# Wider gathered aggregation in passes 4 to 6, with part of the low-half split of p moved to the vector engine

A Trainium2 kernel in raw Bass, reviewed for correctness before it was run.

## The reference

~~~python
import numpy as np
import jax
import jax.numpy as jnp
def _softmax(x, axis=-1):
    return jax.nn.softmax(x, axis=axis)
def _gelu(x):
    return jax.nn.gelu(x, approximate=True)
def _silu(x):
    return jax.nn.silu(x)
def _sigmoid(x):
    return jax.nn.sigmoid(x)
def _layernorm(x, axis=-1, eps=1e-05):
    m = jnp.mean(x, axis=axis, keepdims=True)
    v = jnp.var(x, axis=axis, keepdims=True)
    return (x - m) / jnp.sqrt(v + eps)
def _scatter_add(tgt, idx, src, axis=0):
    return tgt.at[idx].add(src)
def _segment_sum(src, seg, n):
    return jax.ops.segment_sum(src, seg, n)
kernel_name = 'mk_xattn_seq_d2_seqx_r4_074207'
def setup_inputs(seed: int=0):
    np.random.seed(seed)
    _w = jnp.asarray
    def _rec_inputs():
        import jax
        import jax.numpy as jnp
        _rk = jax.random.key(seed)
        x = 0.0002279 + 0.9999 * jax.random.normal(jax.random.fold_in(_rk, 1), (2, 512, 1024), jnp.float32)
        _lenS = 512 - jax.random.randint(jax.random.fold_in(_rk, 7), (2,), 0, max(1, 512 // 4) + 1, jnp.int32)
        _lenS2 = 1024 - jax.random.randint(jax.random.fold_in(_rk, 8), (2,), 0, max(1, 1024 // 4) + 1, jnp.int32)
        _ctx_4096P = jax.random.normal(jax.random.fold_in(_rk, 11), (2, 16, 1024), jnp.float32)
        _ctx_4096c = jax.random.dirichlet(jax.random.fold_in(_rk, 511), 0.3 * jnp.ones((16,), jnp.float32), (2, 1024))
        _ctx_4096t = jnp.einsum('bsk,bkd->bsd', _ctx_4096c, _ctx_4096P)
        _ctx_4096t = _ctx_4096t * jax.lax.rsqrt(jnp.mean(jnp.square(_ctx_4096t)) + 1e-12) * 0.953939
        ctx_4096 = -0.000702761 + 1.00443 * (_ctx_4096t + 0.3 * jax.random.normal(jax.random.fold_in(_rk, 611), (2, 1024, 1024), jnp.float32))
        fside_BxSxS_0 = -0.000132966 + 0.0502041 * jax.random.normal(jax.random.fold_in(_rk, 12), (2, 512, 512), jnp.float32)
        return (x, ctx_4096, fside_BxSxS_0)
    x, ctx_4096, fside_BxSxS_0 = _rec_inputs()
    def _L0_xattn_setup():
        import jax, jax.numpy as jnp
        import numpy as np
        K = 8
        NUM_BLOCKS = 4
        SLOPE = 0.01
        def _lrelu(x):
            return jnp.where(x >= 0, x, SLOPE * x)
        def _knn_indices(xyz, k):
            sq = jnp.sum(xyz * xyz, axis=1)
            d2 = sq[:, :, None] + sq[:, None, :] - 2.0 * jnp.einsum('bdn,bdm->bnm', xyz, xyz)
            _, idx = jax.lax.top_k(-d2, k)
            return idx
        def _group_point(p, idx_t):
            return jnp.take_along_axis(p[:, :, None, :], idx_t, axis=3)
        key = jax.random.key(seed)
        k1, k2, k3, k4 = jax.random.split(key, 4)
        b, n, d = (4, 1024, 64)
        xyz = jax.random.normal(k1, (b, 3, n), dtype=jnp.float32)
        points = jax.random.normal(k2, (b, d, n), dtype=jnp.float32)
        w_center = jax.random.normal(k3, (NUM_BLOCKS, d, d), dtype=jnp.float32) * 0.05
        w_neighbor = jax.random.normal(k4, (NUM_BLOCKS, d, d), dtype=jnp.float32) * 0.05
        return {'xyz': xyz, 'points': points, 'w_center': w_center, 'w_neighbor': w_neighbor}
    _L0_xattn_all = _L0_xattn_setup()
    _L0_xattn_in = {k: v for k, v in _L0_xattn_all.items() if k in ()}
    del _L0_xattn_all
    def _L1_xattn_setup():
        import jax, jax.numpy as jnp
        import numpy as np
        B, N, C, K = (8, 1024, 64, 30)
        EPS_BN = 1e-05
        TINY = 1e-20
        def _knn(p, k):
            xx = jnp.sum(p * p, axis=1)
            pd = 2.0 * jnp.einsum('bdn,bdm->bnm', p, p) - xx[:, :, None] - xx[:, None, :]
            return jax.lax.top_k(pd, k)[1]
        def _bn(h, g, b):
            mu = jnp.mean(h, axis=(0, 1, 2), keepdims=True)
            var = jnp.var(h, axis=(0, 1, 2), keepdims=True)
            return (h - mu) * jax.lax.rsqrt(var + EPS_BN) * g + b
        def _forward(x_loc, x, W1, g1, b1, W2, g2, b2, W3, g3, b3, k):
            Bsz = x.shape[0]
            idx = _knn(x_loc, k)
            bidx = jnp.arange(Bsz)[:, None, None]
            pts = x_loc.transpose(0, 2, 1)
            rel = pts[bidx, idx] - pts[:, :, None, :]
            xr, yr, zr = (rel[..., 0], rel[..., 1], rel[..., 2])
            sxy2 = xr * xr + yr * yr
            r2 = sxy2 + zr * zr
            rho = jnp.sqrt(jnp.maximum(r2, TINY))
            sxy = jnp.sqrt(jnp.maximum(sxy2, TINY))
            deg_r = r2 < TINY
            deg_p = sxy2 < TINY
            theta = jnp.arctan2(jnp.where(deg_r, 0.0, zr), jnp.where(deg_r, 1.0, sxy))
            phi = jnp.arctan2(jnp.where(deg_p, 0.0, yr), jnp.where(deg_p, 1.0, xr))
            sph = jnp.stack([rho, theta, phi], axis=-1)
            feat = jnp.concatenate([sph, sph - jnp.mean(sph, axis=-1, keepdims=True)], axis=-1)
            lrelu = lambda h: jax.nn.leaky_relu(h, 0.2)
            h = lrelu(_bn(feat @ W1.T, g1, b1))
            h = lrelu(_bn(h @ W2.T, g2, b2))
            h = lrelu(_bn(h @ W3.T, g3, b3))
            att = jax.nn.softmax(h[..., 0], axis=-1)
            xk = x.transpose(0, 2, 1)[bidx, idx]
            agg = jnp.einsum('bnkc,bnk->bnc', xk, att)
            return x + agg.transpose(0, 2, 1)
        key = jax.random.key(seed)
        ks = jax.random.split(key, 12)
        return {'x_loc': jax.random.normal(ks[0], (B, 3, N), jnp.float32), 'x': jax.random.normal(ks[1], (B, C, N), jnp.float32), 'W1': jax.random.normal(ks[2], (6, 6), jnp.float32) * 0.4, 'g1': 1.0 + 0.1 * jax.random.normal(ks[3], (6,), jnp.float32), 'b1': 0.1 * jax.random.normal(ks[4], (6,), jnp.float32), 'W2': jax.random.normal(ks[5], (3, 6), jnp.float32) * 0.4, 'g2': 1.0 + 0.1 * jax.random.normal(ks[6], (3,), jnp.float32), 'b2': 0.1 * jax.random.normal(ks[7], (3,), jnp.float32), 'W3': jax.random.normal(ks[8], (1, 3), jnp.float32) * 0.4, 'g3': 1.0 + 0.1 * jax.random.normal(ks[9], (1,), jnp.float32), 'b3': 0.1 * jax.random.normal(ks[10], (1,), jnp.float32), 'k': K}
    _L1_xattn_all = _L1_xattn_setup()
    _L1_xattn_in = {k: v for k, v in _L1_xattn_all.items() if k in ('W1', 'g1', 'b1', 'W2', 'g2', 'b2', 'W3', 'g3', 'b3')}
    del _L1_xattn_all
    return {'x': x, 'ctx_4096': ctx_4096, 'fside_BxSxS_0': fside_BxSxS_0, 'L1_xattn_W1': _L1_xattn_in['W1'], 'L1_xattn_g1': _L1_xattn_in['g1'], 'L1_xattn_b1': _L1_xattn_in['b1'], 'L1_xattn_W2': _L1_xattn_in['W2'], 'L1_xattn_g2': _L1_xattn_in['g2'], 'L1_xattn_b2': _L1_xattn_in['b2'], 'L1_xattn_W3': _L1_xattn_in['W3'], 'L1_xattn_g3': _L1_xattn_in['g3'], 'L1_xattn_b3': _L1_xattn_in['b3']}
def reference(x, ctx_4096, fside_BxSxS_0, L1_xattn_W1, L1_xattn_g1, L1_xattn_b1, L1_xattn_W2, L1_xattn_g2, L1_xattn_b2, L1_xattn_W3, L1_xattn_g3, L1_xattn_b3):
    import jax
    import jax.numpy as jnp
    def _L0_xattn_ref(xyz, points, w_center, w_neighbor):
        import jax, jax.numpy as jnp
        import numpy as np
        K = 8
        NUM_BLOCKS = 4
        SLOPE = 0.01
        def _lrelu(x):
            return jnp.where(x >= 0, x, SLOPE * x)
        def _knn_indices(xyz, k):
            sq = jnp.sum(xyz * xyz, axis=1)
            d2 = sq[:, :, None] + sq[:, None, :] - 2.0 * jnp.einsum('bdn,bdm->bnm', xyz, xyz)
            _, idx = jax.lax.top_k(-d2, k)
            return idx
        def _group_point(p, idx_t):
            return jnp.take_along_axis(p[:, :, None, :], idx_t, axis=3)
        idx = _knn_indices(xyz, K)
        idx_t = jnp.transpose(idx, (0, 2, 1))[:, None, :, :]
        for i in range(NUM_BLOCKS):
            shortcut = points
            p = _lrelu(points)
            g = _group_point(p, idx_t)
            c = jnp.einsum('oi,bin->bon', w_center[i], p)
            gn = jnp.einsum('oi,bikn->bokn', w_neighbor[i], g)
            points = (c + gn.sum(axis=2)) / (K + 1.0) + shortcut
        return points
    def _L1_xattn_ref(x_loc, x, W1, g1, b1, W2, g2, b2, W3, g3, b3, k):
        import jax, jax.numpy as jnp
        import numpy as np
        B, N, C, K = (8, 1024, 64, 30)
        EPS_BN = 1e-05
        TINY = 1e-20
        def _knn(p, k):
            xx = jnp.sum(p * p, axis=1)
            pd = 2.0 * jnp.einsum('bdn,bdm->bnm', p, p) - xx[:, :, None] - xx[:, None, :]
            return jax.lax.top_k(pd, k)[1]
        def _bn(h, g, b):
            mu = jnp.mean(h, axis=(0, 1, 2), keepdims=True)
            var = jnp.var(h, axis=(0, 1, 2), keepdims=True)
            return (h - mu) * jax.lax.rsqrt(var + EPS_BN) * g + b
        def _forward(x_loc, x, W1, g1, b1, W2, g2, b2, W3, g3, b3, k):
            Bsz = x.shape[0]
            idx = _knn(x_loc, k)
            bidx = jnp.arange(Bsz)[:, None, None]
            pts = x_loc.transpose(0, 2, 1)
            rel = pts[bidx, idx] - pts[:, :, None, :]
            xr, yr, zr = (rel[..., 0], rel[..., 1], rel[..., 2])
            sxy2 = xr * xr + yr * yr
            r2 = sxy2 + zr * zr
            rho = jnp.sqrt(jnp.maximum(r2, TINY))
            sxy = jnp.sqrt(jnp.maximum(sxy2, TINY))
            deg_r = r2 < TINY
            deg_p = sxy2 < TINY
            theta = jnp.arctan2(jnp.where(deg_r, 0.0, zr), jnp.where(deg_r, 1.0, sxy))
            phi = jnp.arctan2(jnp.where(deg_p, 0.0, yr), jnp.where(deg_p, 1.0, xr))
            sph = jnp.stack([rho, theta, phi], axis=-1)
            feat = jnp.concatenate([sph, sph - jnp.mean(sph, axis=-1, keepdims=True)], axis=-1)
            lrelu = lambda h: jax.nn.leaky_relu(h, 0.2)
            h = lrelu(_bn(feat @ W1.T, g1, b1))
            h = lrelu(_bn(h @ W2.T, g2, b2))
            h = lrelu(_bn(h @ W3.T, g3, b3))
            att = jax.nn.softmax(h[..., 0], axis=-1)
            xk = x.transpose(0, 2, 1)[bidx, idx]
            agg = jnp.einsum('bnkc,bnk->bnc', xk, att)
            return x + agg.transpose(0, 2, 1)
        return _forward(x_loc, x, W1, g1, b1, W2, g2, b2, W3, g3, b3, k)
    x = _L0_xattn_ref(ctx_4096, x, fside_BxSxS_0, fside_BxSxS_0)
    x = _L1_xattn_ref(ctx_4096, x, L1_xattn_W1, L1_xattn_g1, L1_xattn_b1, L1_xattn_W2, L1_xattn_g2, L1_xattn_b2, L1_xattn_W3, L1_xattn_g3, L1_xattn_b3, 30)
    return x
_drawn_inputs = setup_inputs
def setup_inputs(seed=0):
    import zlib
    import numpy as np
    out = dict(_drawn_inputs(seed))
    spreads = {}
    factors = {}
    for name, (base, spread) in spreads.items():
        noise = np.random.default_rng([zlib.crc32(name.encode()), seed]).standard_normal(out[name].shape)
        drawn = base * np.exp(spread * noise) if base else spread * noise
        out[name] = jnp.asarray(drawn.astype(out[name].dtype))
    for name, factor in factors.items():
        out[name] = (out[name] * factor).astype(out[name].dtype)
    return out
~~~

## The kernel before

This version passed the check below.

Parts that the change does not touch are left out, as marked.

~~~python
from contextlib import ExitStack
import numpy as np
import concourse.bass as bass
from concourse import mybir
F32 = mybir.dt.float32
F32R = mybir.dt.float32r
BF16 = mybir.dt.bfloat16
U32 = mybir.dt.uint32
ALU = mybir.AluOpType
ACT = mybir.ActivationFunctionType
AX_X = mybir.AxisListType.X
P = 128
HALF = 512
K0 = 8
K1 = 30
KP = 32
BLOCKS = 4
SLOPE0 = 0.01
SLOPE1 = 0.2
EPS_BN = 1e-5
TINY = 1e-20
REMOVED = -1.0e38
PI = float(np.pi)
def build(nc, x, ctx, fside, W1, g1, b1, W2, g2, b2, W3, g3, b3, out):
    B, N, C = x.shape
    D = ctx.shape[1]
    CT = C // P
    KT = D // P
    NT = N // P
    TILES = B * NT
    NH = N // HALF
    AB = N // P
    CH = 4
    CHUNKS = TILES // CH
    ITS = B * BLOCKS
    GN = 8
    NG = P // GN
    NS = 6
    U = TILES * K1
    CUTS = (HALF, HALF, HALF, 704)
    PIECES = [((t * P, CUTS[t], 0), (CUTS[t], N, 1)) if t < 4 else ((min(t, 6) * P, N, 1),) for t in range(NT)]
    TURN_IN = {2: {(0, KT - 1): 1}, NT: {}}
    def pieces_done(T):
        return (T // NT) * sum(len(q) for q in PIECES) + sum(len(q) for q in PIECES[:T % NT + 1])
    MIRROR = [[r for r in (range(t + 1, 4), range(max(4, t + 1), NT)) if len(r)] for t in range(NT)]
    def mirrors_done(T):
        return (T // NT) * sum(len(q) for q in MIRROR) + sum(len(q) for q in MIRROR[:T % NT + 1])
    with ExitStack() as st:
        def sb(name, shape, dt):
            return st.enter_context(nc.sbuf_tensor(name, shape, dt))
        def sem(name):
            return st.enter_context(nc.semaphore(name))
        with nc.sbuf_tensor("p_first", [P, KT, N], F32) as p_first:
            pass
        pts_h = sb("pts_h", [P, KT, N], F32R)
        with nc.sbuf_tensor("p_second", [P, KT, N], F32) as p_second:
# ... lines 57 to 59 left out
        with nc.sbuf_tensor("scores0", [P, NT, N], F32) as scores0:
# ... lines 61 to 63 left out
        X = sb("X", [P, B, NT, C], F32)
        with nc.sbuf_tensor("w_raw", [P, 2, CT, C], F32) as w_raw:
# ... lines 66 to 89 left out
        p_d = [nc.dram_tensor(f"p_rows{i}", [N, C], F32, kind="Internal").ap() for i in range(B)]
        a_rows = nc.dram_tensor("a_rows", [CHUNKS, P, P], BF16, kind="Internal").ap()
        bank = [st.enter_context(nc.psum_tensor(f"bank{i}", [P, HALF], F32)) for i in range(6)]
        two = st.enter_context(nc.psum_tensor("bank67", [P, 2, HALF], F32))
# ... lines 94 to 97 left out
        SC = 4
# ... lines 99 to 104 left out
        diag_g = scratch[:, (SC + 1) * N:(SC + 2) * N]
        p_h, p_l = pts_h[:, :, 0:HALF], pts_l[:, :, 0:HALF]
        q_h, q_l = pts_h[:, :, HALF:N], pts_l[:, :, HALF:N]
        NB = 6
        KH = K1 // 2
# ... lines 110 to 120 left out
        l_tmp = scratch[:, 4864:4992]
        aT = more[:, 2, 0:HALF].bitcast(BF16).rearrange("p (n y) -> p n y", y=2)
        rT = scratch[:, 0:512].bitcast(BF16).rearrange("p (n y) -> p n y", y=2)
        att_q = more[:, 0:2, :].rearrange("p s n -> p (s n)").bitcast(BF16) \
            .rearrange("p (n i y) -> p n i y", i=4, y=2)
        GP = 2 * GN
        oa = [scratch[:, 512 + 1024 * i:1536 + 1024 * i].bitcast(BF16).rearrange("p (n a) -> p n a", n=GP)
              for i in range(2)]
        mv = [scratch[:, 2560 + 1024 * i:3584 + 1024 * i].bitcast(BF16)
              .rearrange("p (n i r) -> p n i r", n=GP, i=4) for i in range(2)]
        eq = [scratch[:, 5280 + 256 * i:5536 + 256 * i].bitcast(BF16).rearrange("p (n r) -> p n r", n=GP)
              for i in range(2)]
        iota_a = scratch[:, 4992:5056].bitcast(BF16)
        iota_k = scratch[:, 5056:5072].bitcast(BF16)
        att_flat = [nbr[i][:].rearrange("p m n -> p (m n)") for i in range(2)]
        att_T = [a.rearrange("p (h r t n) -> p h r t n", h=2, r=AB, t=CH) for a in att_flat]
        xT = [(p_h, p_l), (q_h, q_l)]
        AHEAD = 6
        def parts(n):
            m = n % NT
            if n < AHEAD:
                a = x_flat[:, 4 * N + n * HALF:4 * N + (n + 1) * HALF]
                return a, x_flat[:, 7 * N + n % 2 * HALF:7 * N + (n % 2 + 1) * HALF], a
            return p_first[:, m, 0:HALF], p_second[:, m, 0:HALF], p_second[:, m, 0:HALF]
        SUMS = {3: ((0,), (1,)), 4: ((0, 1),), 5: ((0, 1),), 6: ((0, 1),), 7: ((0,), (1,))}
        G_FIRST = min(SUMS)
        sums = [more[:, 3 - i // 2, i % 2 * HALF:(i % 2 + 1) * HALF] for i in range(4)]
        def gathered(it):
            return len(SUMS.get(it, ()))
        def tiles_gathered(it):
            return sum(gathered(i) for i in range(it))
        def landed(it, e, n):
            of = SUMS[it][e]
            i = of[n % len(of)]
            return i, sum(K0 // len(t) for q in SUMS if q < it for t in SUMS[q] if i in t) + n // len(of) + 1
        def own_landed(it, e):
            i = SUMS[it][e][0]
            return i, sum(t[0] == i for q in SUMS if q <= it for t in SUMS[q])
        def joined(it, e):
            return sum(len(t) > 1 for q in SUMS if q < it for t in SUMS[q]) + sum(len(t) > 1 for t in SUMS[it][:e + 1])
        def slots(a, n=1):
            return scratch[:, a * U:(a + n) * U]
        tmp = two[:, :, 0:U]
        def pair(a):
            return slots(a, 2).rearrange("p (h n) -> p h n", h=2)
        def bn_col(a, n):
            return bank[7][:, U + a:U + a + n]
        s_w = [sem(f"w{i}_loaded") for i in range(2)]
        s_stage = [sem(f"stage_loaded{i}") for i in range(KT)]
        s_prm = sem("params_loaded")
        s_const = sem("consts_ready")
        s_wh = sem("w_high_ready")
        s_wl = sem("w_low_ready")
        s_ph = sem("pts_high_ready")
        s_pl0 = sem("pts0_low_ready")
        s_pl1 = sem("pts1_low_ready")
        s_turn = sem("gram_block_turned")
        s_tc = sem("gram_block_mirrored")
        s_sq = sem("squares_ready")
        s_sqmm = sem("squares_used")
        s_nsq = sem("sq_half_ready")
        s_kdone = sem("pts_tile_used")
        s_g = sem("gram_ready")
        s_gc = sem("gram_copied")
        s_v = sem("scores_ready")
        s_v0 = sem("first_scores_ready")
        s_add = [sem(f"squares_added{i}") for i in range(2)]
        s_top = sem("topk_step")
        s_near = sem("nearest_removed")
        s_sel = sem("selection_done")
        s_adj = sem("adj_ready")
        s_diag = sem("adj_diagonal_ready")
        s_adjT = sem("adj_transposed")
        s_nbr = sem("nbr_ready")
        s_dg = sem("gram_diagonal_ready")
        s_x = [sem(f"x_loaded{i}") for i in range(4)]
        s_p32 = sem("p_ready")
        s_pr = sem("p_halves_ready")
        s_p0 = sem("p_high_ready")
        s_p1 = sem("p_low_ready")
        s_wm = sem("wp_done")
        s_qh = sem("q_high_ready")
        s_ql = sem("q_low_ready")
        s_m = sem("agg_done")
        s_pd = [sem(f"p_rows_stored{i}") for i in range(NT)]
        s_sum = [sem(f"rows_landed{i}") for i in range(4)]
        s_own = [sem(f"own_rows_copied{i}") for i in range(4)]
        s_join = sem("sums_joined")
        s_gt = sem("gathered_q_turned")
        s_gqh = sem("gathered_q_high_ready")
        s_gql = sem("gathered_q_low_ready")
        s_xu = sem("x_updated")
        s_link = sem("dve_link")
        s_af = sem("a_index_ready")
        s_aT = sem("a_index_transposed")
        s_ar = sem("a_row_ready")
        s_arow = sem("a_rows_stored")
        s_bc = [sem(f"a_broadcast{i}") for i in range(NB)]
        s_oh = sem("onehot_ready")
        s_ohs = sem("second_onehot_ready")
        s_dist = sem("index_distance_ready")
        s_look = sem("lookup_done")
# ... lines 223 to 246 left out
        MLP = {e: n + 1 for n, e in enumerate(
            ("sqrt", "atan", "bn1s", "bn1a", "bn2s", "bn2a", "bn3s", "bn3a", "exp"))}
        DONE = {"sqrt": 1, "atan": 2, "bn1s": 3, "bn1a": 9, "bn2s": 10, "bn2a": 13, "bn3s": 14, "bn3a": 15,
                "exp": 16}
        STEPS = 3 * (KP // 8) - 1
        FIRST_STEPS = [(0, n) for n in range(8)] + [(T, n + 8 - 8 * T) for n in range(3) for T in (0, 1)] + [(1, 3), (1, 4)]
# ... lines 253 to 255 left out
        STEP_LIST = FIRST_STEPS[82:] + [q for n in range(6) for q in ((NT - 1, 5 + n), (NT + n % 2, n // 2))] \
            + [(T, n) for Q in range(NT + 2, TILES, 2) for n in range(3) for T in (Q, Q + 1)] \
            + [(T, n) for Q in range(NT, TILES, 2) for n in range(3, STEPS) for T in (Q, Q + 1)]
        FIRST_STEPS = FIRST_STEPS[:82]
        STEPS_AT = (2, 3, 2, 3, 2, 3, 2, 2, 2, 2, 1, 2, 2, 1, 2, 1)
        SEL_AT, done = {}, 0
        for g in range(16 * ITS):
            n = STEPS_AT[g % 16] + (5 if g == 0 else 0)
            if done < len(STEP_LIST):
                SEL_AT[g], done = STEP_LIST[done:done + n], done + n
        ADJ_AT = {3: (8, 9), 6: (10, 11), 9: (12, 13), 14: (14, 15)}
        W_AT = NT * 4
        ROWS_AT = {30: 0, 33: 1, 36: 2, 44: 3}
        TURN_AT = {g + (2 if c < CHUNKS - 1 else 1): c for g, c in ROWS_AT.items()}
        G0 = max(SEL_AT) + 1
        M0 = G0 + TILES + 2
        NET = [(0,), (1,), (2,), (3,), (4,), ((5, 0),), ((5, 1),), ((5, 2),), ((6, 0),), ((6, 1), (7, 0)), ((7, 1), (8, 0)),
# ... lines 273 to 275 left out
        def gathered_at(it, m):
            return m + 2 - (NT - gathered(it))
        def turned_bank(it, e):
            return bank[(2 * CT * it + 2 * CT - 3 + e) % 3]
        MIXED = (2, 3, 4, 5, 6, 7, 9, 10, 11, 13)
        FIRST_NEEDS = (1, 1, 2, 3, 4, 5, 8, 8, 9, 12)
        NET_AT = {M0 + i: items for i, items in enumerate(NET)}
        T0 = M0 + len(NET)
        S0 = T0 + 6
        S_END = 2 * (16 * ITS - S0)
        TAIL = 4
        block = st.enter_context(nc.Block())
        def tail_groups(i):
            c, t = i // CH, i % CH
            if c == 0:
                n = 2 * NG - S_END
                return range(S_END + n * t // CH // 2 * 2, S_END + n * (t + 1) // CH // 2 * 2)
            return range(NG * (c + 1) + TAIL * t, NG * (c + 1) + TAIL * (t + 1)) if c < CHUNKS - 1 else range(0)
        @block.sync
        def _(sp):
# ... lines 296 to 324 left out
            for i, (t0, t1) in enumerate(((0, 6), (6, 8))):
                sp.wait_ge(s_p1, AHEAD)
                sp.wait_ge(s_v, TILES - 2 if i else NT - 1)
                sp.dma_start(X[:, 1, t0:t1], x[1].rearrange("(t p) c -> p t c", p=P)[:, t0:t1]) \
# ... lines 329 to 335 left out
            def store_p(n):
                it, m = n // NT, n % NT
                sp.wait_ge(s_p32, n + 1)
                sp.dma_start(p_d[it % B][m * P:(m + 1) * P, :], p_second[:, m, 0:HALF]).then_inc(s_pd[m], 16)
                e = m - NT + gathered(it)
                if e >= 0:
                    if tiles_gathered(it):
                        sp.wait_ge(s_gt, tiles_gathered(it))
                    i, count = own_landed(it, e)
                    sp.dma_start(sums[i], p_second[:, m, 0:HALF]).then_inc(s_own[i], 16)
            STORE_AT = {3: range(3), 6: (3, 4), 8: (5,), 10: (6,), 12: (7,)}
            for c in range(CHUNKS):
# ... lines 348 to 375 left out
        def _(pool):
# ... lines 377 to 393 left out
            def low_part(k, hf):
                cols = slice(hf * HALF, (hf + 1) * HALF)
                pool.wait_ge(s_ph, KT + KT * hf + k + 1)
                pool.tensor_tensor(pts_l[:, k, cols], stage[k][:, cols], pts_h[:, k, cols].bitcast(F32),
                                   ALU.subtract).then_inc(s_pl1, 1)
            def add_norm(T):
                if T in (1, NT + 1):
# ... lines 401 to 417 left out
            def w_low(n):
                t, hi = n % CT, n // CT
                pool.wait_ge(s_wh, n + 1)
                pool.tensor_tensor(wT[:, 1 - hi, t, :], w_raw[:, 1 - hi, t, :], wT[:, hi, t, :].bitcast(F32),
                                   ALU.subtract).then_inc(s_wl, 1)
            def gram_diagonal(T):
                cols = slice((T - NT) * P, (T - NT + 1) * P)
# ... lines 425 to 448 left out
            def p_join(n):
                pool.wait_ge(s_pr, 2 * (n + 1))
                a, b, p = parts(n)
                pool.tensor_tensor(p, a, b, ALU.subtract).then_inc(s_p32, 1)
            def p_low(n):
                it, m = n // NT, n % NT
                pool.wait_ge(s_p0, n + 1)
                if it >= G_FIRST:
                    pool.wait_ge(s_pd[m], 16 * (it - G_FIRST + 1))
                    e = m - NT + gathered(it)
                    if e >= 0:
                        i, count = own_landed(it, e)
                        pool.wait_ge(s_own[i], 16 * count)
                pool.tensor_tensor(p_l[:, m, :], parts(n)[2], p_h[:, m, :].bitcast(F32), ALU.subtract).then_inc(s_p1, 1)
            diagonal(4)
            p_join(0)
# ... lines 465 to 475 left out
            for n in range(4):
                p_low(n)
            diagonal(6)
            gram_diagonal(11)
            p_low(4)
            p_low(5)
            gram_diagonal(12)
            p_join(6)
            p_join(7)
            gram_diagonal(13)
            gram_diagonal(14)
            p_low(6)
            gram_diagonal(15)
            p_low(7)
            diagonal(7)
            for T in range(NT + 1, 14):
                add_norm(T)
            def tables():
                pool.wait_ge(s_prm, 16 * (9 + 6 * B))
                pool.tensor_copy(tab_p[:, 0], tab[:]).then_inc(s_tab, 1)
                pool.wait_ge(s_tab, 1)
                pool.tensor_tensor(tab_rest[:], tab[:], tab_p[:, 0], ALU.subtract).then_inc(s_tab, 1)
                pool.wait_ge(s_tab, 2)
                pool.tensor_copy(tab_p[:, 1], tab_rest[:]).then_inc(s_tab, 1)
                pool.wait_ge(s_tab, 3)
                pool.tensor_tensor(tab_rest[:], tab_rest[:], tab_p[:, 1], ALU.subtract).then_inc(s_tab, 1)
                pool.wait_ge(s_tab, 4)
                pool.tensor_copy(tab_p[:, 2], tab_rest[:]).then_inc(s_tab, 1)
            def gather(it, e, n):
                T = it % B * NT + NT - gathered(it) + e
                i, count = landed(it, e, n)
                if n == 0:
                    pool.wait_ge(s_own[i], 16 * own_landed(it, e)[1])
                elif n < len(SUMS[it][e]):
                    if joined(it, e) > 1:
                        pool.wait_ge(s_join, joined(it, e) - 1)
                else:
                    pool.wait_ge(s_sum[i], 16 * (count - 1))
                first = i != SUMS[it][e][0] and n < len(SUMS[it][e])
                pool.indirect_dma_start(out=sums[i], out_offset=None, in_=p_d[it % B],
                                        in_offset=bass.IndirectOffsetOnAxis(ap=idx[:, T, n:n + 1], axis=0),
                                        compute_op=ALU.bypass if first else ALU.add).then_inc(s_sum[i], 16)
            def gathers(it):
                for m in range(NT):
                    pool.wait_ge(s_pd[m], 16 * (it - G_FIRST + 1))
                for n in range(K0):
                    for e in range(gathered(it)):
                        gather(it, e, n)
                for e in range(gathered(it)):
                    of = SUMS[it][e]
                    if len(of) > 1:
                        for n in range(K0 - len(of), K0):
# ... lines 528 to 530 left out
            for it in range(ITS):
                if it in SUMS:
                    gathers(it)
                for s_ in range(16):
                    g = 16 * it + s_
                    for T in ADJ_AT.get(g, ()):
                        diagonal(T)
                    if g == 3:
                        add_norm(14)
                        add_norm(15)
                    if g == 16:
                        tables()
                    if W_AT + 4 <= g < W_AT + 4 + CT:
                        w_low(CT + g - W_AT - 4)
                    if g == T0:
                        pool.wait_ge(s_att, 1)
                        pool.iota(iota_a, pattern=[[1, P]], base=0, channel_multiplier=0,
                                  allow_small_or_imprecise_dtypes=True).then_inc(s_iota, 1)
                        pool.iota(iota_k, pattern=[[1, KP]], base=0, channel_multiplier=0,
                                  allow_small_or_imprecise_dtypes=True).then_inc(s_iota, 1)
                    if s_ >= NT and it + 1 < ITS:
                        n = 2 * CT * (it + 1) + s_ - NT
                        p_join(n)
                        behind = 2 if it + 1 >= G_FIRST else 1
                        if n % NT >= behind:
                            p_low(n - behind)
                        if n % NT == NT - 1:
                            for k in range(n - behind + 1, n + 1):
                                p_low(k)
        @block.scalar
        def _(act):
            def w_high(n):
                t, hi = n % CT, n // CT
                act.wait_ge(s_w[hi], 16)
                act.copy(wT[:, hi, t, :], w_raw[:, 1 - hi, t, :]).then_inc(s_wh, 1)
            def high_part(k):
                act.wait_ge(s_stage[k], 16)
                act.copy(pts_h[:, k, :], stage[k]).then_inc(s_ph, 1)
            def high_half(k, hf):
                cols = slice(hf * HALF, (hf + 1) * HALF)
                if hf == 0:
                    act.wait_ge(s_stage[k], 32)
                    act.wait_ge(s_g, 4)
                else:
                    act.wait_ge(s_kdone, k + 1)
                act.copy(pts_h[:, k, cols], stage[k][:, cols]).then_inc(s_ph, 1)
# ... lines 577 to 581 left out
            def norm_out(b):
                for hf in range(NH):
                    act.wait_ge(s_sqmm, NH * b + hf + 1)
                    act.wait_ge(s_v0, NH * b + hf + 1)
                    act.activation(sq_half[b][:, hf * HALF:(hf + 1) * HALF], bank[4 + hf][:], ACT.Copy,
                                   scale=-0.5 * P).then_inc(s_nsq, 1)
            def gram_out(T):
# ... lines 589 to 679 left out
            def p_high(n):
                act.wait_ge(s_p32, n + 1)
                if n and n % NT == 0:
                    act.wait_ge(s_m, 2 * CT * (n // NT))
                act.copy(p_h[:, n % NT, :], parts(n)[2]).then_inc(s_p0, 1)
            def q_high(g):
                it, j = g // (2 * CT), g % (2 * CT)
# ... lines 687 to 696 left out
            def a_row_out(c):
                act.wait_ge(s_aT, c + 1)
                if c:
                    act.wait_ge(s_arow, 16 * c)
                act.copy(a_row[:], bank[6][:, 384:HALF]).then_inc(s_ar, 1)
            def onehot_a(u):
                act.wait_ge(s_bc[u % NB], 16 * (u // NB + 1))
# ... lines 704 to 784 left out
            def columns():
                act.wait_ge(s_scT, 1)
                act.copy(aT, bank[6][:].unsqueeze(2).to_broadcast([P, HALF, 2])).then_inc(s_sct, 1)
                act.wait_ge(s_scT, 2)
                act.activation(rT, bank[7][:].unsqueeze(2).to_broadcast([P, HALF, 2]), ACT.Identity,
# ... lines 790 to 795 left out
            def spread_out(q):
                c = q // NG
                act.wait_ge(s_sc, q + 1)
                if q == 0:
                    act.wait_ge(s_m, 2 * CT * (ITS - 1))
                elif q == NG:
                    act.wait_ge(s_m, 2 * CT * ITS)
                elif q % NG == 0:
                    act.wait_ge(s_f, CH * (c - 1))
                act.copy(att_flat[c % 2].rearrange("p (x n) -> p x n", n=P)[:, :, (q % NG) * GN:(q % NG + 1) * GN],
                         bank[6 + q % 2][:].rearrange("p (n x) -> p x n", n=GN)).then_inc(s_scc, 1)
            def xT_high(n):
                if n == 0:
                    act.wait_ge(s_m, 2 * CT * ITS)
                    act.wait_ge(s_xu, NT * (ITS - 1))
                if n == NT:
                    act.wait_ge(s_xu, NT * ITS)
                act.copy(xT[n // NT][0][:, n % NT, :], X[:, n // NT, n % NT, :]).then_inc(s_xTh, 1)
            p_halves(0)
# ... lines 815 to 850 left out
            for it in range(ITS):
# ... lines 852 to 856 left out
                for m in range(NT):
                    if 16 * it + NT + m > S0:
                        spread_out(2 * (16 * it + NT + m - S0) - 2)
                    if it + 1 < ITS:
                        n = NT * (it + 1) + m
                        p_halves(n)
# ... lines 863 to 871 left out
            for i in range(CHUNKS * CT):
                if i < AB and len(tail_groups(i)) <= 2:
                    xT_high(AB + i)
                for n, q in enumerate(tail_groups(i)):
                    if n == 2 and i < AB:
                        xT_high(AB + i)
                    spread_out(q)
        @block.vector
        def _(dve):
# ... lines 881 to 885 left out
            def pts_low(k):
                dve.wait_ge(s_ph, k + 1)
                dve.tensor_tensor(pts_l[:, k, :], stage[k], pts_h[:, k, :].bitcast(F32),
                                  ALU.subtract).then_inc(s_pl0, 1)
            top_step = [0]
            after = {}
            def first_scores(b):
                dve.wait_ge(s_gc, pieces_done(b * NT))
                for hf in range(NH):
                    cols = slice(hf * HALF, (hf + 1) * HALF)
                    out = score[NT][:, cols] if b else score0[:, cols]
                    dve.wait_ge(s_sqmm, NH * b + hf + 1)
# ... lines 898 to 934 left out
            for k in range(KT):
                pts_low(k)
                if k >= 3 and k % 2:
                    dve.wait_ge(s_sq, k + 1)
                    if k > 3:
                        dve.wait_ge(s_add[1], k // 2 - 1)
                    dve.tensor_tensor(acc[1], acc[1], stage[k], ALU.add).then_inc(s_add[1], 1)
            first_scores(0)
            for step in FIRST_STEPS:
                select_step(*step)
            def q_low(g):
                j = g % (2 * CT)
                dve.wait_ge(s_qh, g + 1)
                w = HALF - (j // CT) * gathered(g // (2 * CT)) * P
                dve.tensor_tensor(q_l[:, j, 0:w], bank[g % 3][:, 0:w], q_h[:, j, 0:w].bitcast(F32),
                                  ALU.subtract).then_inc(s_ql, 1)
            def gathered_q_low(it, e):
                m = CT - gathered(it) + e
                dve.wait_ge(s_gqh, tiles_gathered(it) + e + 1)
                dve.tensor_tensor(q_l[:, CT:2 * CT, m * P:(m + 1) * P],
                                  turned_bank(it, e)[:].rearrange("p (t n) -> p t n", t=CT),
                                  q_h[:, CT:2 * CT, m * P:(m + 1) * P].bitcast(F32),
                                  ALU.subtract).then_inc(s_gql, 1)
            def x_update(g):
                dst = X[:, g // NT % B, g % NT, :]
                dve.wait_ge(s_wm, g + 1)
                dve.scalar_tensor_tensor(dst, bank[3 + g % 3][:], 1.0 / (K0 + 1.0), dst,
                                         ALU.mult, ALU.add).then_inc(s_xu, 1)
            def index_rows(c):
                src = idx[:, CH * c:CH * (c + 1), :].rearrange("p t k -> p (t k)")
                dve.wait_ge(s_sel, CH * (c + 1))
                if c:
                    dve.wait_ge(s_aT, c)
                link(dve.tensor_scalar(i_u, src, 3, None, ALU.logical_shift_right))
                link(dve.tensor_copy(a_f, i_u))
                link(dve.tensor_scalar(i_u, src, AB - 1, None, ALU.bitwise_and))
                dve.tensor_copy(r_all[:, CH * c:CH * (c + 1), :].rearrange("p t k -> p (t k)"), i_u) \
                    .then_inc(s_af, 1)
            def onehot_a(u):
                dve.wait_ge(s_bc[u % NB], 16 * (u // NB + 1))
                dve.tensor_scalar(bc[u % NB], bc[u % NB], part[:, 0:1], None, ALU.is_equal) \
                    .then_inc(s_oh, 1)
            def pick_r(u):
                T, k0 = u // 2, (u % 2) * KH
                dve.wait_ge(s_af, T // CH + 1)
# ... lines 980 to 997 left out
            def mix(n, c, dst, src, w, first=True, last=True):
                acc = tmp[:, c % 2]
                for j, a in enumerate(src):
                    if j == 0 and first:
                        dve.wait_ge(s_first, n + 1)
                    elif j < len(src) - 1:
# ... lines 1004 to 1010 left out
            def bn_partial(first, n, some, last):
                for c in some:
                    link(dve.bn_stats(small[:, 6 * c:6 * c + 6], slots(first + c)))
                for c in some:
                    link(dve.bn_aggr(small[:, 40 + 2 * c:42 + 2 * c], small[:, 6 * c:6 * c + 6]))
                if not last:
                    return
                both = small[:, 40:40 + 2 * n].rearrange("p (c s) -> p s c", s=2)
                t = bn_col(18, n)
# ... lines 1020 to 1023 left out
            def bn_variance(layer, n):
# ... lines 1025 to 1027 left out
                tt(t, mean, stat[:, 16:16 + n], ALU.mult)
                tt(stat[:, 34:34 + n], ex2, t, ALU.subtract)
                dve.tensor_scalar(stat[:, 34:34 + n], stat[:, 34:34 + n], EPS_BN, None,
                                  ALU.add).then_inc(s_mlp, 1)
            def bn_coefficients(n, gain, bias, ev):
# ... lines 1033 to 1042 left out
                dve.tensor_tensor(stat[:, 58:58 + n], prm[:, bias:bias + n], t,
                                  ALU.subtract).then_inc(s_mlp, 1)
            def leaky(first, n, ev, left=0, step=0):
                dve.wait_ge(s_act, DONE[ev] - left)
                h = slots(first, n)
                if not step:
                    stt(h, h, SLOPE1, h, ALU.mult, ALU.max)
                    return
                dve.scalar_tensor_tensor(h, h, SLOPE1, h, ALU.mult, ALU.max).then_inc(s_mix, 1)
                dve.wait_ge(s_mix, step)
            own_k = own[:].unsqueeze(3).to_broadcast([P, 3, TILES, K1])
            def grid(a):
                return slots(a).rearrange("p (t k) -> p t k", t=TILES)
            def network(n):
                Y, Xa, M, A, big = pair(0), pair(2), pair(4), pair(6), pair(8)
                S, R, Q = tmp[:, 0], tmp[:, 1], slots(5)
# ... lines 1059 to 1154 left out
                if n == 47:
                    leaky(0, 1, "bn3a")
                    link(dve.tensor_reduce(small[:, 0:TILES], grid(0), AX_X, ALU.max))
                    dve.tensor_tensor(grid(0), grid(0), small[:, 0:TILES].unsqueeze(2)
                                      .to_broadcast([P, TILES, K1]), ALU.subtract).then_inc(s_mlp, 1)
                if n == 48:
                    dve.wait_ge(s_act, DONE["exp"])
# ... lines 1162 to 1172 left out
            def att_parts(c):
# ... lines 1174 to 1176 left out
                def twice(a):
                    return a.unsqueeze(2).to_broadcast([P, P, 2])
                link(dve.tensor_copy(att_q[:, cols, 0], twice(h)))
                link(dve.tensor_tensor(att_q[:, cols, 2], twice(h), att_q[:, cols, 0], ALU.subtract))
                link(dve.tensor_tensor(l_tmp, bank[6][:, cols], h, ALU.subtract))
                link(dve.tensor_copy(att_q[:, cols, 1], twice(l_tmp)))
                dve.tensor_tensor(att_q[:, cols, 3], twice(l_tmp), att_q[:, cols, 1],
                                  ALU.subtract).then_inc(s_attq, 1)
            def onehots(h):
                n0 = GP * h
# ... lines 1187 to 1192 left out
                def against(out, col, row, m):
                    return dve.tensor_tensor(
                        out.rearrange("p n (x y) -> p n x y", y=2),
                        col[:, n0:n0 + GP].unsqueeze(2).to_broadcast([P, GP, m // 2, 2]),
# ... lines 1197 to 1206 left out
            def xT_low(n):
                dve.wait_ge(s_xTh, n + 1)
                hi, lo = xT[n // NT]
                dve.tensor_tensor(lo[:, n % NT, :], X[:, n // NT, n % NT, :], hi[:, n % NT, :].bitcast(F32),
                                  ALU.subtract).then_inc(s_xTl, 1)
            def side(g):
                for T, n in SEL_AT.get(g, ()):
# ... lines 1214 to 1219 left out
                    if 0 <= u < 2 * TILES:
                        pick_r(u)
                for m in NET_AT.get(g, ()):
                    network(m)
                if g == T0 - 1:
                    index_columns()
                if g == T0 + 3:
                    for c in range(CHUNKS):
                        att_parts(c)
                if g >= S0:
                    onehots(g - S0)
                if g > 16 * ITS - AB:
                    xT_low(g - 16 * ITS + AB - 1)
            for it in range(ITS):
                for j in range(2 * CT):
                    side(16 * it + j)
                    q_low(2 * CT * it + j)
                for m in range(NT):
                    side(16 * it + NT + m)
                    if 0 <= gathered_at(it, m) < gathered(it):
                        gathered_q_low(it, gathered_at(it, m))
                    x_update(NT * it + m)
            def result(i):
                dst = X[:, i // NT, i % NT, :]
                dve.wait_ge(s_f, i + 1)
                if i < TILES - 1:
                    dve.tensor_tensor(dst, bank[i % 3][:], dst, ALU.add).then_inc(s_fo, 1)
                    return
                for hf in range(2):
                    cols = slice(hf * C // 2, (hf + 1) * C // 2)
                    dve.wait_ge(s_f, TILES + hf)
                    dve.tensor_tensor(dst[:, cols], bank[(0, 3)[hf]][:, cols], dst[:, cols], ALU.add).then_inc(s_fo, 1)
            xT_low(AB - 1)
            for i in range(CHUNKS * CT):
                for n, q in enumerate(tail_groups(i)):
                    if q % 2 == 0:
                        onehots(q // 2)
                    if n == 1 and i:
                        result(i - 1)
                    if n == 3 and i < AB:
                        xT_low(AB + i)
                if i and len(tail_groups(i)) <= 1:
                    result(i - 1)
                if i < AB and len(tail_groups(i)) <= 3:
                    xT_low(AB + i)
            result(CHUNKS * CT - 1)
        @block.tensor
        def _(pe):
            def norms(b):
# ... lines 1269 to 1272 left out
                for hf in range(NH):
# ... lines 1274 to 1276 left out
                    for i, a in enumerate(sums):
                        mm = pe.matmul(bank[4 + hf][:], mean_mat[:], a[:, hf * HALF:(hf + 1) * HALF],
                                       start=(i == 0), stop=(i == len(sums) - 1))
                    mm.then_inc(s_sqmm, 1)
# ... lines 1281 to 1296 left out
            def ready(k, c0):
                pe.wait_ge(s_pl1, (0 if c0 < HALF else KT) + k + 1)
            def product(T, k, c0, c1, o):
                t = T % NT
# ... lines 1301 to 1303 left out
                pe.matmul(o, pts_h[:, k, rows], pts_l[:, k, cols], start=False, stop=False)
                return pe.matmul(o, pts_l[:, k, rows], pts_h[:, k, cols], start=False, stop=(k == KT - 1))
            def first_grams():
                def row_block(T, k):
# ... lines 1308 to 1357 left out
            gram(11)
            adj_turn(5)
            gram(12)
            gram(13)
            gram(14)
            gram(15)
            adj_turn(6)
            norms(1)
            def aggregate(g, units=1):
                it, j = g // (2 * CT), g % (2 * CT)
                b, hf = it % B, j // CT
                w = HALF - hf * gathered(it) * P
                if it < B and j % CT == 0:
                    pe.wait_ge(s_nbr, NT * it + NT // 2 * (hf + 1))
                for u in range(g, g + units):
                    if u >= 3:
                        pe.wait_ge(s_ql, u - 2)
                    else:
                        pe.wait_ge(s_gc, pieces_done((10, 14, 11)[u]))
                for m in range(NT):
                    if j == 0:
                        pe.wait_ge(s_p1, NT * it + m + 1)
                    for u in range(g, g + units):
                        t = u % CT
                        for part_, p in enumerate((p_h, p_l)):
                            mm = pe.matmul(bank[u % 3][:, 0:w], p[:, m, t * P:(t + 1) * P],
                                           nbr[b][:, m, hf * HALF:hf * HALF + w],
                                           start=(m == 0 and part_ == 0), stop=(m == NT - 1 and part_ == 1))
                        if m == NT - 1:
                            mm.then_inc(s_m, 1)
            def wp(g):
                it, m = g // NT, g % NT
                hf, cols = m // CT, slice(m % CT * P, (m % CT + 1) * P)
                hi = 0 if it < 2 else 1
                if m % CT == 0:
                    pe.wait_ge(s_ql, 2 * CT * it + CT * (hf + 1))
                if g in (0, 2 * NT):
                    pe.wait_ge(s_wl, CT if g == 0 else 2 * CT)
                if g >= 3:
                    pe.wait_ge(s_xu, g - 2)
                elif g:
                    pe.wait_ge(s_nsq, 2 * NH)
                else:
# ... lines 1401 to 1410 left out
            def turn_gathered(it, e):
                of = SUMS[it][e]
                if len(of) > 1:
                    pe.wait_ge(s_join, joined(it, e))
# ... lines 1415 to 1422 left out
            def turn_a(c):
# ... lines 1424 to 1426 left out
                else:
                    pe.wait_ge(s_nbr, TILES)
                pe.transpose(bank[6][:, 384:HALF], a_f, ident[:]).then_inc(s_aT, 1)
            def lookup(u):
                pe.wait_ge(s_ohs if u % 2 else s_oh, u // 2 + 1)
# ... lines 1432 to 1552 left out
_INS = ["x", "ctx_4096", "fside_BxSxS_0", "L1_xattn_W1", "L1_xattn_g1", "L1_xattn_b1", "L1_xattn_W2",
        "L1_xattn_g2", "L1_xattn_b2", "L1_xattn_W3", "L1_xattn_g3", "L1_xattn_b3"]
def kernel(**inputs):
# ... lines 1556 to 1559 left out
    for name in _INS:
# ... lines 1561 to 1563 left out
        args.append(nc.dram_tensor(f"in_{name}", a.shape, mybir.dt.from_np(a.dtype), kind="ExternalInput").ap())
    shape = arrays["in_x"].shape
    out = nc.dram_tensor("out_dram", shape, F32, kind="ExternalOutput").ap()
# ... lines 1567 to 1570 left out
~~~

## The change

The change takes a second row tile of passes 4, 5 and 6 off the TensorE aggregation and forms it with accumulating indirect DMAs instead. Each gathered tile gets a pair of partial-sum buffers, (0, 1) for the first and (2, 3) for the second, so two DMA chains per tile run side by side and are joined at the end. To relieve GpSimd, the low halves of tiles 0, 2 and 4 of passes 5 to 7 are computed on VectorE under a new semaphore, `s_p1v`. The aggregation picks the semaphore and its count with `by_vector` and `lows_done`.

~~~diff
--- before.py
+++ after.py
@@ -141,9 +141,9 @@
             if n < AHEAD:
                 a = x_flat[:, 4 * N + n * HALF:4 * N + (n + 1) * HALF]
                 return a, x_flat[:, 7 * N + n % 2 * HALF:7 * N + (n % 2 + 1) * HALF], a
             return p_first[:, m, 0:HALF], p_second[:, m, 0:HALF], p_second[:, m, 0:HALF]
-        SUMS = {3: ((0,), (1,)), 4: ((0, 1),), 5: ((0, 1),), 6: ((0, 1),), 7: ((0,), (1,))}
+        SUMS = {3: ((0,), (1,)), 4: ((0, 1), (2, 3)), 5: ((0, 1), (2, 3)), 6: ((0, 1), (2, 3)), 7: ((0,), (1,))}
         G_FIRST = min(SUMS)
         sums = [more[:, 3 - i // 2, i % 2 * HALF:(i % 2 + 1) * HALF] for i in range(4)]
         def gathered(it):
             return len(SUMS.get(it, ()))
@@ -157,8 +157,13 @@
             i = SUMS[it][e][0]
             return i, sum(t[0] == i for q in SUMS if q <= it for t in SUMS[q])
         def joined(it, e):
             return sum(len(t) > 1 for q in SUMS if q < it for t in SUMS[q]) + sum(len(t) > 1 for t in SUMS[it][:e + 1])
+        def by_vector(n):
+            return n // NT in LOW_PASSES and n % NT in (0, 2, 4)
+        def lows_done(n):
+            return sum(by_vector(k) == by_vector(n) for k in range(n + 1))
+        LOW_PASSES = range(5, ITS)
         def slots(a, n=1):
             return scratch[:, a * U:(a + n) * U]
         tmp = two[:, :, 0:U]
         def pair(a):
@@ -197,8 +202,9 @@
         s_p32 = sem("p_ready")
         s_pr = sem("p_halves_ready")
         s_p0 = sem("p_high_ready")
         s_p1 = sem("p_low_ready")
+        s_p1v = sem("p_low_by_vector_ready")
         s_wm = sem("wp_done")
         s_qh = sem("q_high_ready")
         s_ql = sem("q_low_ready")
         s_m = sem("agg_done")
@@ -551,9 +557,9 @@
                     if s_ >= NT and it + 1 < ITS:
                         n = 2 * CT * (it + 1) + s_ - NT
                         p_join(n)
                         behind = 2 if it + 1 >= G_FIRST else 1
-                        if n % NT >= behind:
+                        if n % NT >= behind and not by_vector(n - behind):
                             p_low(n - behind)
                         if n % NT == NT - 1:
                             for k in range(n - behind + 1, n + 1):
                                 p_low(k)
@@ -954,8 +960,14 @@
                 dve.tensor_tensor(q_l[:, CT:2 * CT, m * P:(m + 1) * P],
                                   turned_bank(it, e)[:].rearrange("p (t n) -> p t n", t=CT),
                                   q_h[:, CT:2 * CT, m * P:(m + 1) * P].bitcast(F32),
                                   ALU.subtract).then_inc(s_gql, 1)
+            def p_low(n):
+                it, m = n // NT, n % NT
+                dve.wait_ge(s_p0, n + 1)
+                dve.wait_ge(s_pd[m], 16 * (it - G_FIRST + 1))
+                dve.tensor_tensor(p_l[:, m, :], p_second[:, m, 0:HALF], p_h[:, m, :].bitcast(F32),
+                                  ALU.subtract).then_inc(s_p1v, 1)
             def x_update(g):
                 dst = X[:, g // NT % B, g % NT, :]
                 dve.wait_ge(s_wm, g + 1)
                 dve.scalar_tensor_tensor(dst, bank[3 + g % 3][:], 1.0 / (K0 + 1.0), dst,
@@ -1237,8 +1249,10 @@
                 for m in range(NT):
                     side(16 * it + NT + m)
                     if 0 <= gathered_at(it, m) < gathered(it):
                         gathered_q_low(it, gathered_at(it, m))
+                    if m >= 2 and it + 1 < ITS and by_vector(NT * (it + 1) + m - 2):
+                        p_low(NT * (it + 1) + m - 2)
                     x_update(NT * it + m)
             def result(i):
                 dst = X[:, i // NT, i % NT, :]
                 dve.wait_ge(s_f, i + 1)
@@ -1375,9 +1389,9 @@
                     else:
                         pe.wait_ge(s_gc, pieces_done((10, 14, 11)[u]))
                 for m in range(NT):
                     if j == 0:
-                        pe.wait_ge(s_p1, NT * it + m + 1)
+                        pe.wait_ge(s_p1v if by_vector(NT * it + m) else s_p1, lows_done(NT * it + m))
                     for u in range(g, g + units):
                         t = u % CT
                         for part_, p in enumerate((p_h, p_l)):
                             mm = pe.matmul(bank[u % 3][:, 0:w], p[:, m, t * P:(t + 1) * P],
~~~

## The check

The check is the build for the chip, then a run in the instruction-level simulator with its race detector on. The run must end, and the outputs must be finite and agree with the reference within bounds. The ways it can end:

A. it passes
B. a data race: two accesses to the same memory (SBUF, PSUM or DRAM) that nothing orders, a PSUM bank conflict among them
C. a semaphore race: a wait that different increments can meet, or an increment or clear that is not ordered with a wait and can change what the wait sees
D. deadlock or hang: instructions wait on each other for ever, whether the build finds the cycle, the simulator stops, or the run times out
E. NaN or inf turns up in an output or on the way
F. wrong values: finite, but they differ from the reference by more than the check allows
G. a read of memory that was never written or still holds another tile's data, or an access out of bounds
H. the build refuses the kernel: no space, an operand or instruction that the hardware rules do not allow, or a check of the builder such as low-precision accumulation
I. the chip stops the program with an error

## The review, before the run

With B=2, N=1024 and C=512: NT=8, CT=4, ITS=8, K0=8. The new table gives `gathered(it)` = 2 for passes 3 to 7. Passes 4 to 6 are the first in which two tiles each own a pair of sums.

**Gather chain on GpSimd (least trusted).** `gathers(it)` loops `for n in range(K0)` outside and `for e in range(gathered(it))` inside. The joins come only after that whole loop, under `if len(of) > 1`. The joining lines are not shown, but they follow a loop over the last `len(of)` gathers of each tile, so a join needs those gathers.

Pass 4 in program order:
- `gather(4,0,0)`: waits `s_own[0]` >= 32 and adds into sums[0].
- `gather(4,1,0)`: waits `s_own[2]` >= 16 and adds into sums[2].
- `gather(4,0,1)`: takes `n < len(SUMS[it][e])`. `joined(4,0)` is 0 + 1 = 1, so there is no wait, and it bypass-writes sums[1].
- `gather(4,1,1)`: `joined(4,1)` is 0 + 2 = 2, so it runs `pool.wait_ge(s_join, joined(it, e) - 1)`, that is `s_join >= 1`.

No earlier join exists, because pass 3 has only one-buffer tiles. The first `s_join` increment is the join of tile (4,0). That join needs `gather(4,0,2)` to `gather(4,0,7)`, which stand behind this wait in the same in-order GpSimd stream. So the wait cannot be met, whichever engine performs the join.

The old table had at most one paired tile per pass. There, `joined - 1` always named the join of an earlier pass: `gather(5,0,1)` waited for 1, already produced in pass 4. With (2, 3) added, the "previous join" is the sibling tile of the same pass. The wait is also unneeded there, since sums[3] is not used by tile 0.

Consequences: GpSimd stops at the start of pass 4 (g = 64). TensorE's `turn_gathered(4,0)` waits `s_join` >= 1. `p_join(40)` never runs, so `s_p32` stays at 40 and pass 5 gets no p. Passes 5 and 6 have the same shape: `gather(5,1,1)` would need 3 when only 2 joins could exist.

**Own rows and landing counts.** `own_landed(4,1)` is (2, 1) and `own_landed(7,1)` is (1, 2), matching one `s_own` increment per `store_p`. `landed` counts 8 per single buffer and 4 per paired one, as issued. Reuse of sums[1] after pass 3 is ordered: `sp.wait_ge(s_gt, tiles_gathered(it))` precedes the own-row DMA, and GpSimd waits for `s_own[0]`.

**Memory under sums[2] and sums[3].** They lie in `more[:, 2]`, and `aT` overlays sums[2]. `aT` is written after `s_scT`, around T0, close to pass 6's use of sums[2]. The hidden step positions leave some race risk, but it lies after pass 4. The first own-row write to sums[2] comes near g = 63. Selection ends at g = 43, since 94 remaining steps are spent by then.

**VectorE `p_low`.** GpSimd skips tiles 0, 2 and 4 through `not by_vector(n - behind)`. Its closing loop covers only tiles 6 and 7. VectorE issues those three at m = 2, 4 and 6. Each tile is therefore done exactly once.

`lows_done` counts same-kind tiles up to n, and `s_p1` and `s_p1v` each rise in issue order. VectorE waits `s_p0` >= n+1. ScalarE's `p_high` has by then waited `s_m` for the previous pass, so overwriting `p_l[:, m]` is safe against that pass's matmuls. When VectorE reaches `p_low` for tile m-2, it has already issued the current pass's `x_update` for tile m-2, and this move likely adds no cycle.

**Shapes and banks.** `w = HALF - hf * gathered(it) * P` is 256, as pass 3 already ran. `turned_bank(4, e)` gives banks 1 and 2. `gathered_q_low` falls at m = 4 and 5. The arithmetic of `p_low` is unchanged, so numerics are not a concern. One extra semaphore is unlikely to exhaust the supply.

Chances: A 3%, B 3%, C 1%, D 90%, E 0.5%, F 1%, G 0.5%, H 0.5%, I 0.5%.

Forecast: D

## The result

The version deadlocked.

~~~text
DeadlockException: Deadlock detected!
simulate(): machine quiescent with 5 timeline(s) still parked — deadlock:
  core 0 I-1821: parked on SemWait { wait: SyncWait { sync_type: semaphore, id: 141, ant_name: Some("p_ready"), wait_mode: sem_ge_imm, wait_value: Some(41), wait_reg: None }, receive_overhead_ns: 4 }
  core 0 I-220: parked on SemWait { wait: SyncWait { sync_type: semaphore, id: 141, ant_name: Some("p_ready"), wait_mode: sem_ge_imm, wait_value: Some(41), wait_reg: None }, receive_overhead_ns: 0 }
  core 0 I-3165: parked on SemWait { wait: SyncWait { sync_type: semaphore, id: 143, ant_name: Some("p_high_ready"), wait_mode: sem_ge_imm, wait_value: Some(41), wait_reg: None }, receive_overhead_ns: 11 }
  core 0 I-7485: parked on SemWait { wait: SyncWait { sync_type: semaphore, id: 166, ant_name: Some("sums_joined"), wait_mode: sem_ge_imm, wait_value: Some(1), wait_reg: None }, receive_overhead_ns: 12 }
  core 0 I-780: parked on SemWait { wait: SyncWait { sync_type: semaphore, id: 166, ant_name: Some("sums_joined"), wait_mode: sem_ge_imm, wait_value: Some(1), wait_reg: None }, receive_overhead_ns: 8 }
  Core 0: PL waits for an instruction of its own.
  Core 0: PL is stuck at I-780 (RegisterMove, just before kernel.py:521): sums_joined (Sem166) is 0 and must be >= 1. PL I-832 (TensorTensor, kernel.py:536) would add 1, but comes 27 instructions after this wait, on the same engine; 5 more instructions would add to it.
  Core 0: PE is stuck at I-7485 (EventSemaphore, just before kernel.py:1434): sums_joined (Sem166) is 0 and must be >= 1. PL I-832 (TensorTensor, kernel.py:536) would add 1, but comes 27 instructions after I-780, where PL is stuck; 5 more instructions would add to it.
  Core 0: ACT is stuck at I-1821 (EventSemaphore, just before kernel.py:690): p_ready (Sem141) is 40 and must be >= 41. PL I-837 (TensorTensor, kernel.py:458) would add 1, but comes 30 instructions after I-780, where PL is stuck; 23 more instructions would add to it.
  Core 0: DVE is stuck at I-3165 (EventSemaphore, just before kernel.py:968): p_high_ready (Sem143) is 40 and must be >= 41. ACT I-1822 (TensorCopy, kernel.py:690) would add 1, but comes 1 instruction after I-1821, where ACT is stuck; 23 more instructions would add to it.
  Core 0: SP is stuck at I-220 (DMACopy, kernel.py:345): p_ready (Sem141) is 40 and must be >= 41. PL I-837 (TensorTensor, kernel.py:458) would add 1, but comes 30 instructions after I-780, where PL is stuck; 23 more instructions would add to it.
~~~

## The repair

A later version passed the same check. Against the failing version:

~~~diff
--- before.py
+++ after.py
@@ -507,20 +507,20 @@
                 pool.tensor_tensor(tab_rest[:], tab_rest[:], tab_p[:, 1], ALU.subtract).then_inc(s_tab, 1)
                 pool.wait_ge(s_tab, 4)
                 pool.tensor_copy(tab_p[:, 2], tab_rest[:]).then_inc(s_tab, 1)
             def gather(it, e, n):
                 T = it % B * NT + NT - gathered(it) + e
                 i, count = landed(it, e, n)
                 if n == 0:
                     pool.wait_ge(s_own[i], 16 * own_landed(it, e)[1])
                 elif n < len(SUMS[it][e]):
-                    if joined(it, e) > 1:
-                        pool.wait_ge(s_join, joined(it, e) - 1)
+                    if joined(it, -1):
+                        pool.wait_ge(s_join, joined(it, -1))
                 else:
                     pool.wait_ge(s_sum[i], 16 * (count - 1))
                 first = i != SUMS[it][e][0] and n < len(SUMS[it][e])
                 pool.indirect_dma_start(out=sums[i], out_offset=None, in_=p_d[it % B],
                                         in_offset=bass.IndirectOffsetOnAxis(ap=idx[:, T, n:n + 1], axis=0),
                                         compute_op=ALU.bypass if first else ALU.add).then_inc(s_sum[i], 16)
             def gathers(it):
                 for m in range(NT):
                     pool.wait_ge(s_pd[m], 16 * (it - G_FIRST + 1))
~~~

## Why

The fault is one wait in `gather` whose target, under the new `SUMS`, is a join later in the same GpSimd stream. In `gather`, every gather with 0 < n < `len(SUMS[it][e])` runs these lines:

`if joined(it, e) > 1:`
`pool.wait_ge(s_join, joined(it, e) - 1)`

`joined(it, e)` counts the paired tiles of all earlier passes, plus those of this pass up to and including tile e. Subtracting one means "every join before this tile's own".

With the old table, passes 4, 5 and 6 had one paired tile each. `joined` was 1, 2 and 3, so pass 4 did not wait and passes 5 and 6 waited for 1 and 2. Those joins belonged to earlier passes and stood earlier in the stream.

The change makes pass 4 `((0, 1), (2, 3))`, so `joined(4, 0)` is 1 and `joined(4, 1)` is 2. In code order on GpSimd, the waiter comes first. `gathers(4)` issues n = 0 for both tiles, then n = 1 for tile 0 without a wait, then reaches n = 1 for tile 1 and waits for `s_join` >= 1.

The holder comes later: the joins follow the whole `for n in range(K0)` loop, in the final loop over e. Pass 3 has only single-buffer tiles, so no join has run. GpSimd therefore waits for its own later instruction.

The tool says the same. PL is parked just before kernel.py:521, with `sums_joined` at 0 and needing 1. The incrementing TensorTensor at kernel.py:536 "comes 27 instructions after this wait, on the same engine". It and "5 more" make six joins, which is two paired tiles in each of three passes.

The other four engines follow from this:
- TensorE needs `s_join` >= 1, which fits `turn_gathered(4, 0)` with `joined(4, 0)` = 1.
- `p_ready` stays at 40 because `p_join(40)`, tile 0 of pass 5, comes after `gathers(4)` in GpSimd's order.
- ScalarE (`p_high`) and the sync queue (`store_p`) both wait for `p_ready` >= 41.
- VectorE's `p_low(40)` waits for `p_high_ready` >= 41, which ScalarE cannot give.

The new VectorE `p_low` is thus a victim in the report, not part of the cycle.

The repair replaces both uses with `joined(it, -1)`. With e = -1 the slice `SUMS[it][:e + 1]` is empty, so only joins of earlier passes count. The wait is absent in pass 4, is 2 in pass 5 and is 4 in pass 6. Pass 7 has only one-buffer tiles and never reaches this branch. GpSimd has issued all the awaited joins before it enters the pass, so each wait can be met.

This cures the fault and does not hide it. The second buffer of a pair is overwritten with `ALU.bypass`, so it must not be written before an earlier pass's join has read it. Waiting for all joins of earlier passes keeps that order. The dropped dependence on the sibling was not needed, because tile 0 uses sums 0 and 1 while tile 1 uses 2 and 3.

The repair leaves `by_vector`, `lows_done`, `s_p1v` and the moved `p_low` unchanged, and the repaired version passed. They have nothing to do with the fault. No run of a version with the moved `p_low` but the old `SUMS` is shown.

## On a chip

The chip would hang as well: GpSimd would sit at a semaphore wait whose only increments lie behind it in its own instruction stream. This rests on the code and the tool's report, and on "Debugging Trainium Hangs" in the Trainium skill, which lists an unsatisfiable set of semaphore waits as a cause of kernel hangs. No run on a chip is shown.

## The review in hindsight

The review was right, and for the right reason. The deciding step was to evaluate `joined(4,1)` as 0 + 2 = 2 and write out GpSimd's program order: the wait `s_join >= 1` at `gather(4,1,1)`, then the gathers n = 2 to 7 of tile 0, then the first join. Comparing with the old table, where `joined - 1` was 0 in pass 4 and named a join of an earlier pass in passes 5 and 6, showed why the line had worked before and had stopped working without being edited.

The joining lines are left out, so the review argued that the wait fails "whichever engine performs the join". The tool shows the join on GpSimd itself, which shortens the cycle but does not alter the outcome. Its predicted consequences, `s_p32` held at 40 and TensorE waiting for `s_join` >= 1, match the report.

The residual race risk it noted around `aT` and sums[2] did not appear in the repaired run, which passed with the race detector on.

## What to carry to other kernels

When a table gains a second entry per trip, re-evaluate every count derived from it with real numbers, including in lines the diff does not touch: "all but my own" can come to include a sibling of the same trip. For each such wait, find the instruction that gives the increment and check that it stands earlier in the waiting engine's own stream, or on an engine that can reach it while this one waits. If the wait protects a buffer from reuse, check that its count reaches the last earlier use of that buffer, with the increments for other buffers that the same semaphore counts before it, and takes in none that can come only after the wait.
